# A change to a kernel

A Trainium2 kernel in raw Bass. Each change is traced through the code before it is run; then its result is given, and at the end why.

## The inputs

From the reference program:

~~~python
kernel_name = 'mk_xattn_ffn_d1_seqx_r2_58cb96'
~~~

The reference program's inputs, by name, type and shape:

~~~text
x: float32 [2, 2048, 512]
ctx_768: float32 [2, 77, 384]
L0_xattn_Wq: float32 [512, 512]
L0_xattn_bq: float32 [512]
L0_xattn_Wk: float32 [384, 512]
L0_xattn_bk: float32 [512]
L0_xattn_Wv: float32 [384, 512]
L0_xattn_bv: float32 [512]
L0_xattn_Wo: float32 [512, 512]
L0_xattn_bo: float32 [512]
L0_ffn_U1: float32 [512, 128]
L0_ffn_V1: float32 [128, 2048]
L0_ffn_b1: float32 [2048]
L0_ffn_U2: float32 [2048, 128]
L0_ffn_V2: float32 [128, 512]
L0_ffn_b2: float32 [512]
~~~

## The kernel

This version passes the check below. Parts that the changes do not touch are left out, as marked.

~~~python
import concourse.bass as bass
from concourse import mybir
from contextlib import ExitStack
F32 = mybir.dt.float32
F32R = mybir.dt.float32r
ALU = mybir.AluOpType
ACT = mybir.ActivationFunctionType
AX = mybir.AxisListType
P = 128
B, S, D = 2, 2048, 512
KV, CKV = 77, 384
H = 16
DH = D // H
GH = P // DH
G = H // GH
GW = GH * KV
HKV = H * KV
NCH = -(-HKV // P)
KD = D // P
KC = CKV // P
R, FF = 128, 2048
NFF = FF // P
# ... lines 23 to 25 left out
PAIRS = [(c, g) for g in range(G) for c in range(NCH) if c * P < (g + 1) * GW and (c + 1) * P > g * GW]
NP = len(PAIRS)
TA = 256
NA = B * S // TA
TPB = S // P
TB = 512
UB = TB // P
NB = B * S // TB
def num(j, b, d=0):
    return 2 * j + (b + d)
def there(total, j, b, d):
    return not isinstance(j, int) or 0 <= 2 * j + b + d < total
def shift(j, b, d):
    return j + (b + d) // 2, (b + d) % 2
def is_block(n, j, b):
    return isinstance(j, int) and 2 * j + b == n
def until(eng, sem, value):
    if not isinstance(value, int) or value > 0:
        eng.wait_ge(sem, value)
def pairs(eng, total, body):
    head = 2 if total > 8 else 1
    for j in range(head):
        body(j)
    with eng.Fori(head, total // 2 - 1) as j:
        body(j)
    body(total // 2 - 1)
    body(total // 2)
def xattn_ffn(nc, x, ctx, wq, bq, wk, bk, wv, bv, wo, bo, u1, v1, b1, u2, v2, b2, out):
    x_t = x.rearrange("b (t p) d -> (b t) p d", p=P)
    y_dram = nc.dram_tensor("y_between", [B * S, D], F32).ap()
    y_t = y_dram.rearrange("(t p) d -> t p d", p=P)
    y_b = y_dram.rearrange("(n t p) d -> n p t d", p=P, t=UB)
    out_t = out.rearrange("b (t p) d -> (b t) p d", p=P)
    stack = ExitStack()
    with stack:
        def sb(name, shape, dt=F32):
            return stack.enter_context(nc.sbuf_tensor(name, shape, dt))
        def sem(name):
            return stack.enter_context(nc.semaphore(name))
# ... lines 65 to 67 left out
        kb_t = sb("kblk_r", [P, B * 2 * G * GW], F32R)
        kblk = kb_t[:, :].rearrange("p (b h g w) -> p b h g w", b=B, h=2, g=G)
        vb_t = sb("vblk_r", [P, B * 2 * NP * P], F32R)
        vblk = vb_t[:, :].rearrange("p (b h c n) -> p b h c n", b=B, h=2, c=NP)
# ... lines 72 to 77 left out
        pt = pt_t[:, :].rearrange("p (h c t) -> p h c t", h=2, c=NCH)
        z2t = wqo_r[:, 0:2 * KD * TB].rearrange("p (h k t) -> p h k t", h=2, k=KD)
        u1_r = zt_t[:, 0:2 * KD * R].rearrange("p (h k n) -> p h k n", h=2, k=KD)
        v2_r = zt_t[:, 2 * KD * R:2 * KD * R + 2 * D].rearrange("p (h n) -> p h n", h=2)
# ... lines 82 to 88 stand in the diff
        xb = xs[:, 4 * D:].rearrange("p (s d) -> p s d", s=4)
        ss = sb("ss", [P, 4 * NCH * P])
        sc = ss[:, :].rearrange("p (s w) -> p s w", s=4)
        hg = ss[:, 0:4 * TB].rearrange("p (s t) -> p s t", s=4)
        fw = sb("fw", [P, 2 * FF + KD * R + D])
# ... lines 94 to 97 left out
        wo_f = xb
        vpl_f = fw[:, 0:B * NP * P].rearrange("p (b c n) -> p b c n", b=B, c=NP)
        wk_f = fw[:, B * NP * P:B * NP * P + KC * D].rearrange("p (k n) -> p k n", k=KC)
# ... lines 101 to 105 left out
        v1_f = fw[:, 0:FF]
        u2_f = fw[:, FF:2 * FF].rearrange("p (k n) -> p k n", k=NFF)
        u1_f = fw[:, 2 * FF:2 * FF + KD * R].rearrange("p (k n) -> p k n", k=KD)
        v2_f = fw[:, 2 * FF + KD * R:]
# ... lines 110 to 114 left out
        bq_c, bk_c, b1_c = bias_c[:, 0:G], bias_c[:, G:2 * G], bias_c[:, 2 * G:]
# ... lines 116 to 128 left out
        bank = [stack.enter_context(nc.psum_tensor(f"bank{i}", [P, 512], F32)) for i in range(4, 8)]
        ps_s = stack.enter_context(nc.psum_tensor("ps_s", [P, 4, 512], F32))
        B4, B5, B6, B7 = bank
# ... lines 132 to 135 left out
        y_out = [sem(f"y_out{i}") for i in range(4)]
        in_wk, in_wv, in_wo, in_ctx = (sem(n) for n in ("in_wk", "in_wv", "in_wo", "in_ctx"))
        in_wq = [sem(f"in_wq{i}") for i in range(2)]
        in_bias, in_bv, in_bo, in_b2, bias_turned = (sem(n) for n in ("in_bias", "in_bv", "in_bo", "in_b2", "bias_turned"))
# ... lines 140 to 146 left out
        stats_done, mv_done, var_done, rstd_done, z_done = (
            sem(n) for n in ("stats_done", "mv_done", "var_done", "rstd_done", "z_done"))
# ... lines 149 to 152 left out
        pt_full, pt_hi, pt_lo, pv_full, ot_hi, ot_lo, o_full, xb_done, y_done = (
            sem(n) for n in ("pt_full", "pt_hi", "pt_lo", "pv_full", "ot_hi", "ot_lo", "o_full",
                             "xb_done", "y_done"))
        ffn_hi = [sem(f"ffn_hi_{n}") for n in ("u1", "v1", "v2", "u2")]
        ffn_lo = [sem(f"ffn_lo_{n}") for n in ("u1", "v1", "v2", "u2")]
# ... lines 158 to 161 left out
        z2t_full, z2t_hi, z2t_lo, p1_full, p1_hi, p1_lo = (
            sem(n) for n in ("z2t_full", "z2t_hi", "z2t_lo", "p1_full", "p1_hi", "p1_lo"))
        h_full, h_gelu, h_hi, h_hi_act, h_lo, h_lo_pool, u2_done, q2_hi, q2_lo, o2_full, o2_done = (
            sem(n) for n in ("h_full", "h_gelu", "h_hi", "h_hi_act", "h_lo", "h_lo_pool", "u2_done", "q2_hi", "q2_lo",
                             "o2_full", "o2_done"))
        PASSES = ((0, 0), (0, 1), (1, 0))
        def tile_row(j, b, u):
            return 2 * j + (b * TPB + u)
# ... lines 170 to 178 left out
        def k_heads(b, part):
            for i in range(GH):
                p0 = i * DH
# ... lines 182 to 187 stand in the diff
                return value if isinstance(value, int) else sp.snap(value)
            def load_x(j, b):
                jj, bb = j, b
                for u in range(2):
                    k = 2 * bb + u
                    row = held(tile_row(jj, bb, u))
                    until(sp, z_done, 2 * (2 * jj + bb - 2) + u + 1)
                    sp.dma_start(xa[:, k, :], x_t[row, :, :]).then_inc(in_x[k], 16)
            sp.dma_start(ctx_f, ctx.rearrange("b k c -> k b c")).then_inc(in_ctx, 16)
            load_x(0, 0)
            sp.dma_start(wk_f, wk.rearrange("(k p) n -> p k n", p=P)).then_inc(in_wk, 16)
            for half in range(2):
                sp.dma_start(wq_half(wq_f, half),
                             wq_half(wq.rearrange("(k p) n -> p k n", p=P), half)).then_inc(in_wq[half], 16)
            load_x(0, 1)
            sp.dma_start(wv_f, wv.rearrange("(k p) n -> p k n", p=P)).then_inc(in_wv, 16)
            sp.dma_start(wo_f, wo.rearrange("(k p) n -> p k n", p=P)).then_inc(in_wo, 16)
            load_x(1, 0)
            load_x(1, 1)
            sp.wait_ge(v_copied, 2)
            sp.wait_ge(zeroed, 2)
# ... lines 209 to 213 left out
            def load_ffn():
                sp.wait_ge(vb_lo, B)
                sp.wait_ge(k_full, 1)
                sp.dma_start(v1_f, v1).then_inc(in_ffn, 16)
                sp.dma_start(u2_f, u2.rearrange("(k p) n -> p k n", p=P)).then_inc(in_ffn, 16)
                sp.dma_start(u1_f, u1.rearrange("(k p) n -> p k n", p=P)).then_inc(in_ffn, 16)
                sp.dma_start(v2_f, v2).then_inc(in_ffn, 16)
            def load_y(j, b):
                at, used = held(j + b * (S // TB)), held(UB * (2 * j + b - 1))
                until(sp, z2_done, used)
                until(sp, yb_done, used)
                sp.dma_start(ya[b], y_b[at, :, :, :]).then_inc(in_y[b], 16)
            def body(j):
                for b in range(2):
                    if is_block(0, j, b):
                        sp.wait_ge(wo_lo, 1)
                    if is_block(3, j, b):
# ... lines 231 to 242 stand in the diff
                        sp.wait_ge(z_done, 2 * NA)
                        load_y(0, 0)
                    if is_block(NA, j, b):
                        for k in range(2, 4):
# ... lines 247 to 252 stand in the diff
                            row = held(tile_row(j, b, u))
                            until(sp, y_out[k], 16 * j)
                            sp.dma_start(xb[:, k, :], x_t[row, :, :]).then_inc(in_xb[k], 16)
            pairs(sp, NA, body)
            for k in range(4):
                sp.wait_ge(y_out[k], 16 * (NA // 2))
            def body2(j):
                for b in range(2):
                    if there(NB, j, b, 2):
                        load_y(j + 1, b)
                    if there(NB, j, b, -1):
                        jj, bb = shift(j, b, -1)
                        for t in range(UB):
                            row = held(UB * jj + (bb * TPB + t))
                            sp.wait_ge(o2_done, UB * num(j, b, -1) + t + 1)
# ... lines 268 to 270 left out
            for b in range(2):
                sp.wait_ge(outs[b], 16 * UB * (NB // 2))
        @block.gpsimd
        def _(pool):
# ... lines 275 to 289 left out
            pool.memset(kb_t[:, :].bitcast(F32), 0.0).then_inc(zeroed, 1)
# ... lines 291 to 293 left out
            pool.tensor_tensor(wq_half(wq_r[:, 1, :, :], 1), wq_half(wq_f, 1),
                               wq_half(wq_r[:, 0, :, :], 1).bitcast(F32), ALU.subtract).then_inc(wq_lo_pool, 1)
# ... lines 296 to 298 left out
            pool.tensor_tensor(wo_r[:, 1, :, :], wo_f, wo_r[:, 0, :, :].bitcast(F32),
                               ALU.subtract).then_inc(wo_lo, 1)
            def heads(t, k):
                return t[:, k, 0:HKV].rearrange("p (h w) -> p h w", h=H)
            def subtract_max(j, b, u):
                k = 2 * b + u
                pool.wait_ge(s_max, 2 * num(j, b) + u + 1)
                pool.tensor_tensor(heads(sc, k), heads(sc, k),
                                   smax[:, k, :].unsqueeze(2).broadcast_to([P, H, KV]),
                                   ALU.subtract).then_inc(s_sub, 1)
            def normalise(j, b, u):
                k = 2 * b + u
                pool.wait_ge(s_rec, 2 * num(j, b) + u + 1)
# ... lines 312 to 314 left out
            def x_plus_bo(j, b, u):
                k = 2 * b + u
                if is_block(0, j, b) and u == 0:
                    pool.wait_ge(in_bo, 16)
                pool.wait_ge(in_xb[k], 16 * (j + 1))
                pool.tensor_tensor(xb[:, k, :], xb[:, k, :], bias_row[:, :], ALU.add).then_inc(xb_done, 1)
            def rstd2_of(j, b):
                n = 2 * j + b
                pool.wait_ge(mv2, UB * (n + 1))
                until(pool, z2_done, UB * n)
                pool.tensor_tensor(var_b[:, :, 0], mv_b[:, :, 1], eps_c[:, :], ALU.add).then_inc(var2, 1)
                pool.wait_ge(var2, n + 1)
# ... lines 327 to 332 stand in the diff
                        subtract_max(j, b, 0)
                    if is_block(1, j, b) or is_block(2, j, b):
                        bb = num(j, b, -1)
                        pool.wait_ge(vb_hi, bb + 1)
                        pool.tensor_tensor(vblk[:, bb, 1, :, :], vpl_f[:, bb, :, :],
                                           vblk[:, bb, 0, :, :].bitcast(F32), ALU.subtract).then_inc(vb_lo, 1)
# ... lines 339 to 346 stand in the diff
                        subtract_max(j, b, 1)
                        if not is_block(0, j, b):
                            normalise(j, b, 0)
                    if there(NA, j, b, 3):
# ... lines 351 to 367 stand in the diff
                        if c % 2 and there(NB, j, b, 0):
                            pool.wait_ge(h_hi_act, 8 * num(j, b) + c // 2 + 1)
# ... lines 370 to 375 stand in the diff
                            y_plus_b2(*shift(j, b, 1), c - 12)
            pairs(pool, NB, body2)
        @block.scalar
        def _(act):
            for row, v in ((0, bq), (G, bk), (2 * G, b1)):
                n = v.shape[0] // P
                act.dma_start(bias_f[row:row + n, :], v.rearrange("(g p) -> g p", p=P)).then_inc(in_bias, 16)
            act.dma_start(bias_row[:, :], bv.partition_broadcast(P)).then_inc(in_bv, 16)
            def turned_z(j, b):
                n = 2 * j + b
                for u, bk_ in ((0, B6), (1, B4)):
                    act.wait_ge(zt_full, 2 * n + u + 1)
                    act.activation(zt[:, 0, :, u * P:(u + 1) * P],
                                   bk_[:, :].rearrange("p (k t) -> p k t", k=KD), ACT.Copy).then_inc(zt_hi, 1)
            def q_high(j, b, half):
                n = 2 * j + b
                act.wait_ge(q_full, 2 * n + half + 1)
                for i in range(2):
                    g = 2 * half + i
                    hi = act.activation(qt[:, b, 0, g, :], B4[:, i * TA:(i + 1) * TA], ACT.Identity,
                                        bias=bq_c[:, g:g + 1])
                hi.then_inc(q_hi, 1)
            def k_high(b):
                for dst, src in k_heads(b, 0):
                    last = act.activation(dst, src, ACT.Copy)
                last.then_inc(kb_hi, 1)
            for half in range(2):
                act.wait_ge(in_wq[half], 16)
                act.activation(wq_half(wq_r[:, 0, :, :], half), wq_half(wq_f, half), ACT.Copy).then_inc(wq_hi, 1)
# ... lines 405 to 413 left out
            act.activation(wo_r[:, 0, :, :], wo_f, ACT.Copy).then_inc(wo_hi, 1)
            q_high(0, 0, 1)
            turned_z(0, 1)
            def probs_high(j, b, u, parts):
                s = 2 * (2 * j + b) + u
                for part in parts:
# ... lines 420 to 422 left out
                    act.activation(pt[:, 0, c0:c0 + nch, u * P:(u + 1) * P],
                                   bk_[:, 0:nch * P].rearrange("p (c t) -> p c t", c=nch),
                                   ACT.Copy).then_inc(pt_hi, 1)
            def exponent(j, b, u):
                k = 2 * b + u
                act.wait_ge(s_sub, 2 * num(j, b) + u + 1)
                act.activation(sc[:, k, 0:HKV], sc[:, k, 0:HKV], ACT.Exp).then_inc(s_exp, 1)
            def v_high(b):
                act.activation(vblk[:, b, 0, :, :], vpl_f[:, b, :, :], ACT.Copy).then_inc(vb_hi, 1)
            def heads_high(j, b):
                n = 2 * j + b
                for half, bk_ in ((0, B5), (1, B6)):
                    act.wait_ge(pv_full, 2 * n + half + 1)
# ... lines 436 to 444 stand in the diff
                               z2_bank(j, b, t).rearrange("p (k t) -> p k t", k=KD),
                               ACT.Copy).then_inc(z2t_hi, 1)
            def p1_high(j, b):
                act.wait_ge(p1_full, 2 * j + b + 1)
                act.activation(p1t[:, b, 0, :], p1_bank(j, b)[:, :], ACT.Copy).then_inc(p1_hi, 1)
            def body(j):
                for b in range(2):
                    before, after = there(NA, j, b, -1), there(NA, j, b, 1)
                    for u in range(2):
                        if before:
                            probs_high(*shift(j, b, -1), u, (0, 1))
                        if after:
                            q_high(*shift(j, b, 1), u)
                        if before:
                            probs_high(*shift(j, b, -1), u, (2,))
                        if u == 0 and is_block(1, j, b):
                            act.wait_ge(v_placed, 16 * N_PIECES)
                            v_high(0)
                        if u == 0 and is_block(0, j, b):
                            act.wait_ge(v_copied, 2)
                            act.dma_start(bias_row[:, :], bo.partition_broadcast(P)).then_inc(in_bo, 16)
                        if u == 0 and there(NA, j, b, 0):
                            exponent(j, b, 0)
                    if there(NA, j, b, 2):
                        turned_z(j + 1, b)
                    if is_block(NA - 2, j, b):
                        act.wait_ge(q_full, 2 * NA)
                        act.wait_ge(in_ffn, 4 * 16)
# ... lines 473 to 492 stand in the diff
            def q2_high(j, b):
                act.wait_ge(u2_done, NFF * (2 * j + b + 1))
                act.activation(q2t[:, 0, :], (B4, B5)[b][:, :], ACT.Copy).then_inc(q2_hi, 1)
            def body2(j):
                for b in range(2):
# ... lines 498 to 511 stand in the diff
                                act.wait_ge(h_gelu, n + 1)
                                act.activation(hs[:, c % 4, 0, :], hg[:, c % 4, :], ACT.Copy)\
                                   .then_inc(h_hi_act, 1)
                        if c == 3 and there(NB, j, b, -1):
                            q2_high(*shift(j, b, -1))
                        if c in TURNS and there(NB, j, b, 1):
                            turned_z2(*shift(j, b, 1), TURNS.index(c))
                        if c == 13 and there(NB, j, b, 1):
                            p1_high(*shift(j, b, 1))
            pairs(act, NB, body2)
        @block.vector
        def _(dve):
# ... lines 524 to 532 left out
            def norm_z(j, b):
                n = 2 * j + b
                dve.wait_ge(rstd_done, n + 1)
                for u in range(2):
                    k = 2 * b + u
                    until(dve, zt_full, 2 * n + u - 1)
                    dve.tensor_scalar(z[:, u, :], xa[:, k, :], mv[:, k, 0:1], rstd[:, k:k + 1],
                                      ALU.subtract, ALU.mult).then_inc(z_done, 1)
            def turned_z(j, b):
                n = 2 * j + b
                for u, bk_ in ((0, B6), (1, B4)):
                    dve.wait_ge(zt_hi, 2 * n + u + 1)
                    dve.tensor_tensor(zt[:, 1, :, u * P:(u + 1) * P],
                                      bk_[:, :].rearrange("p (k t) -> p k t", k=KD),
                                      zt[:, 0, :, u * P:(u + 1) * P].bitcast(F32),
                                      ALU.subtract).then_inc(zt_lo, 1)
            def q_low(j, b, half):
                n = 2 * j + b
                dve.wait_ge(q_hi, 2 * n + half + 1)
                for i in range(2):
                    g = 2 * half + i
                    lo = dve.scalar_tensor_tensor(qt[:, b, 1, g, :], B4[:, i * TA:(i + 1) * TA],
                                                  bq_c[:, g:g + 1], qt[:, b, 0, g, :].bitcast(F32),
                                                  ALU.add, ALU.subtract)
                lo.then_inc(q_lo, 1)
            def k_low(b):
                dve.wait_ge(kb_hi, b + 1)
                for (dst, src), (hi, _) in zip(k_heads(b, 1), k_heads(b, 0)):
                    last = dve.tensor_tensor(dst, src, hi.bitcast(F32), ALU.subtract)
                last.then_inc(kb_lo, 1)
# ... lines 563 to 578 left out
            for g in range(G):
                src = ps_s[:, g // 3, (g % 3) * B * KV:(g % 3 + 1) * B * KV]
                last = dve.tensor_scalar(kt_f[:, g, :, :].rearrange("p b w -> p (b w)"), src,
# ... lines 582 to 614 left out
            def probs_low(j, b, u, parts):
                s = 2 * (2 * j + b) + u
                for part in parts:
# ... lines 618 to 620 left out
                    dve.tensor_tensor(pt[:, 1, c0:c0 + nch, u * P:(u + 1) * P],
                                      bk_[:, 0:nch * P].rearrange("p (c t) -> p c t", c=nch),
                                      pt[:, 0, c0:c0 + nch, u * P:(u + 1) * P].bitcast(F32),
                                      ALU.subtract).then_inc(pt_lo, 1)
            def heads_low(j, b):
                n = 2 * j + b
                for half, bk_ in ((0, B5), (1, B6)):
                    dve.wait_ge(ot_hi, 2 * n + half + 1)
                    dve.tensor_tensor(ot[:, 1, 2 * half:2 * half + 2, :],
                                      bk_[:, :].rearrange("p (g t) -> p g t", g=2),
                                      ot[:, 0, 2 * half:2 * half + 2, :].bitcast(F32),
                                      ALU.subtract).then_inc(ot_lo, 1)
            def y_sum(j, b, u):
                k, s = 2 * b + u, 2 * (2 * j + b) + u
                dve.wait_ge(o_full, s + 1)
# ... lines 636 to 645 stand in the diff
                dve.bn_stats(stats_b[:, t, :], ya[b][:, t, :]).then_inc(stats2, 1)
                dve.wait_ge(stats2, n + 1)
                dve.memset(stall[:, :], 0.0)
                dve.bn_aggr(mv_b[:, t, :], stats_b[:, t, :]).then_inc(mv2, 1)
            def norm_z2(j, b, t):
                n = 2 * j + b
                dve.wait_ge(rstd2, n + 1)
                until(dve, z2t_full, UB * (n - 1) + t + 1)
                dve.tensor_scalar(z2[:, t, :], ya[b][:, t, :], mv_b[:, t, 0:1], rstd_b[:, t, :],
                                  ALU.subtract, ALU.mult).then_inc(z2_done, 1)
            def turned_z2(j, b, t):
                dve.wait_ge(z2t_hi, UB * (2 * j + b) + t + 1)
                dve.tensor_tensor(z2t[:, 1, :, t * P:(t + 1) * P],
                                  z2_bank(j, b, t).rearrange("p (k t) -> p k t", k=KD),
                                  z2t[:, 0, :, t * P:(t + 1) * P].bitcast(F32),
                                  ALU.subtract).then_inc(z2t_lo, 1)
            def p1_low(j, b):
# ... lines 663 to 668 stand in the diff
                    for u in range(2):
                        if here:
                            clip(j, b, u)
                        if before:
                            probs_low(*shift(j, b, -1), u, (0,))
                        if is_block(0, j, b) and u == 1:
# ... lines 675 to 679 left out
                        if u == 0 and is_block(0, j, b):
                            v_sum(1)
                            for k in range(4):
                                last = dve.memset(sc[:, k, HKV:], 0.0)
                            last.then_inc(pad_zero, 1)
                        if u == 1 and here and not is_block(0, j, b):
                            sums(j, b, 0)
                        if after and not (is_block(0, j, b) and u == 1):
                            q_low(*shift(j, b, 1), u)
                        if before:
                            probs_low(*shift(j, b, -1), u, (2,))
                        if u == 0 and is_block(0, j, b):
# ... lines 692 to 699 stand in the diff
                            for t in range(UB):
                                norm_z2(0, 0, t)
                    if there(NA, j, b, 2):
                        turned_z(j + 1, b)
                    if is_block(NA - 2, j, b):
                        for t in range(UB):
                            norm_stats2(0, 0, t)
# ... lines 707 to 724 stand in the diff
                dve.tensor_tensor(q2t[:, 1, :], (B4, B5)[b][:, :], q2t[:, 0, :].bitcast(F32),
                                  ALU.subtract).then_inc(q2_lo, 1)
            def out_sum(j, b, t):
                n = UB * (2 * j + b) + t
                dve.wait_ge(o2_full, n + 1)
                dve.wait_ge(yb_done, n + 1)
# ... lines 731 to 753 stand in the diff
                            turned_z2(*shift(j, b, 1), TURNS.index(c))
                        if c in DOWNS and there(NB, j, b, -1):
                            out_sum(*shift(j, b, -1), DOWNS.index(c))
                        if c in (7, 8, 9, 10) and there(NB, j, b, 2):
                            norm_stats2(j + 1, b, c - 7)
                        if c in (12, 13, 14, 15) and there(NB, j, b, 2):
                            norm_z2(j + 1, b, c - 12)
                        if c == 13 and there(NB, j, b, 1):
                            p1_low(*shift(j, b, 1))
            pairs(dve, NB, body2)
        @block.tensor
        def _(pe):
            def product(ps, lhs, rhs, first=True, last=True):
                for i, (a, c) in enumerate(PASSES):
                    mm = pe.matmul(ps, lhs(a), rhs(c), start=first and i == 0,
                                   stop=last and i == len(PASSES) - 1)
                return mm
            def turn_z(j, b):
                n = 2 * j + b
                for u, bk_ in ((0, B6), (1, B4)):
# ... lines 774 to 781 left out
                    for k in range(KD):
                        last = pe.transpose(bk_[:, k * P:(k + 1) * P], z[:, u, k * P:(k + 1) * P],
                                            ident[:, :])
                    last.then_inc(zt_full, 1)
            def project_q(j, b, half):
# ... lines 787 to 790 left out
                for i in range(2):
                    g = 2 * half + i
                    for k in range(KD):
                        last = product(B4[:, i * TA:(i + 1) * TA],
                                       lambda a: wq_r[:, a, k, g * P:(g + 1) * P],
                                       lambda a: zt[:, a, k, :], k == 0, k == KD - 1)
                last.then_inc(q_full, 1)
            def scores(j, b, u):
# ... lines 799 to 801 left out
                for g in range(G):
                    last = product(ps_s[:, g, 0:GW], lambda a: qt[:, b, a, g, u * P:(u + 1) * P],
                                   lambda a: kblk[:, b, a, g, :])
                last.then_inc(s_full, 1)
            def turn_probs(j, b, u, parts):
                k, n = 2 * b + u, 2 * j + b
                s = 2 * n + u
                for part in parts:
# ... lines 810 to 825 left out
                    for c in range(4 * part, min(4 * part + 4, NCH)):
                        last = pe.transpose(bk_[:, (c % 4) * P:(c % 4 + 1) * P],
                                            sc[:, k, c * P:(c + 1) * P], ident[:, :])
                    last.then_inc(pt_full, 1)
            def weigh_values(j, b):
                n = 2 * j + b
                pe.wait_ge(pt_lo, 6 * n + 6)
                for half, bk_ in ((0, B5), (1, B6)):
                    if half and (not isinstance(j, int) or n + 3 < NA):
                        pe.wait_ge(zt_lo, 2 * (n + 3) + 1)
                    for i in range(2):
                        g = 2 * half + i
                        mine = [(q, c) for q, (c, gg) in enumerate(PAIRS) if gg == g]
                        for q, c in mine:
                            last = product(bk_[:, i * TA:(i + 1) * TA], lambda a: vblk[:, b, a, q, :],
                                           lambda a: pt[:, a, c, :], q == mine[0][0], q == mine[-1][0])
                    last.then_inc(pv_full, 1)
            def project_out(j, b, u):
# ... lines 844 to 846 left out
                for k in range(KD):
                    last = product(B7[:, :], lambda a: ot[:, a, k, u * P:(u + 1) * P],
                                   lambda a: wo_r[:, a, k, :], k == 0, k == KD - 1)
                last.then_inc(o_full, 1)
            def turn_z2(j, b, t):
                n = 2 * j + b
                pe.wait_ge(z2_done, UB * n + t + 1)
                if is_block(0, j, b):
                    until(pe, z2t_lo, t - 1)
                elif t == 0:
                    until(pe, p1_lo, n)
                else:
                    pe.wait_ge(z2t_lo, UB * n + t)
                for k in range(KD):
                    last = pe.transpose(z2_bank(j, b, t)[:, k * P:(k + 1) * P], z2[:, t, k * P:(k + 1) * P],
                                        ident[:, :])
                last.then_inc(z2t_full, 1)
            def project_u1(j, b):
                n = 2 * j + b
                pe.wait_ge(z2t_lo, UB * (n + 1))
                for k in range(KD):
                    last = product(p1_bank(j, b)[:, :], lambda a: u1_r[:, a, k, :], lambda a: z2t[:, a, k, :],
                                   k == 0, k == KD - 1)
                last.then_inc(p1_full, 1)
            def v_product(b):
                for k in range(KC):
                    last = pe.matmul((B5, B7)[b][0:KV, :], ctxt_f[:, k, b, :], wv_f[:, k, :],
                                     start=k == 0, stop=k == KC - 1)
                last.then_inc(v_full, 1)
# ... lines 876 to 881 left out
            for k in range(KC):
                for b in range(B):
                    o = (k * B + b) * KV
                    last = pe.transpose(B7[:, o:o + KV], ctx_f[:, b, k * P:(k + 1) * P], ident[0:KV, 0:KV])
            last.then_inc(ctx_turned, 1)
# ... lines 887 to 892 left out
            for g in range(G):
                for k in range(KC):
                    last = pe.matmul(ps_s[:, g // 3, (g % 3) * B * KV:(g % 3 + 1) * B * KV],
# ... lines 896 to 898 left out
            last.then_inc(k_full, 1)
# ... lines 900 to 902 left out
            pe.wait_ge(in_wv, 16)
            v_product(0)
            pe.wait_ge(wq_lo_pool, 1)
# ... lines 906 to 911 stand in the diff
                    for u in range(2):
                        if is_block(1, j, b) and u == 0:
                            pe.wait_ge(kb_lo, 2)
                        if here:
                            scores(j, b, u)
                        if is_block(0, j, b) and u == 0:
                            v_product(1)
                        if before:
# ... lines 920 to 925 stand in the diff
                            turn_probs(*shift(j, b, -1), u, (2,))
                        if there(NA, j, b, -2):
                            if isinstance(j, int) and num(j, b, -2) == 0 and u == 0:
                                pe.wait_ge(wo_lo, 1)
                                pe.wait_ge(v_copied, 2)
                            project_out(j - 1, b, u)
                    if there(NA, j, b, 2):
# ... lines 933 to 956 stand in the diff
                    pe.wait_ge(h_lo_pool, 8 * n + (c + 1) // 2)
                else:
# ... lines 959 to 979 stand in the diff
                        if c < 3 and there(NB, j, b, -1):
                            project_u2(*shift(j, b, -1), NFF + c - 3)
                        if c in TURNS and there(NB, j, b, 1):
                            turn_z2(*shift(j, b, 1), TURNS.index(c))
                        if c in DOWNS and there(NB, j, b, -1):
                            project_v2(*shift(j, b, -1), DOWNS.index(c))
                        if c == 12 and there(NB, j, b, 1):
                            project_u1(*shift(j, b, 1))
            pairs(pe, NB, body2)
# ... lines 989 to 1005 left out
~~~

## The check

Each version is built for the chip and then run in the instruction-level simulator with its race detector on. The run must end, and the outputs must be finite and agree with the reference within bounds. A version can fail by a data race, a semaphore race, a deadlock, NaN or inf, wrong values, a read of memory that it has not written, or a refusal by the build. The simulator fills memory that was never written with NaN and refuses most reads of bytes that still belong to an earlier tile. The race detector takes semaphore waits and drains, with what follows from them, as order. Queue order serves between TensorE's matmuls and transposes, except in the row-tile case below; on another engine it does not order a compute instruction's write after an earlier compute instruction's read, whatever the distance. It also counts as data races, when nothing orders them, two engines on one PSUM bank and 32-partition quadrant, reads included; two matmuls from different row tiles of one tiling mode into one bank and quadrant; and two Pool instructions in which different Q7 cores both read or both write the same 16 partitions, the cores being counted from each operand's start partition. A wait on an engine's compute instruction covers its earlier compute instructions. Most reads of SBUF or PSUM bytes last written under another tensor's name are refused, padding included.

## Change 1, to the kernel above

~~~diff
--- before.py
+++ after.py
@@ -82,7 +82,9 @@
         v1_r = kb_t[:, 0:2 * FF].rearrange("p (h n) -> p h n", h=2)
         p1t = qt_t[:, 0:4 * TB].rearrange("p (b h t) -> p b h t", b=2, h=2)
         q2t = qt_t[:, 4 * TB:6 * TB].rearrange("p (h t) -> p h t", h=2)
-        u2_r = vb_t[:, 0:2 * NFF * R].rearrange("p (h k n) -> p h k n", h=2, k=NFF)
+        u2_parts = [vb_t[:, 0:2 * NP * R].rearrange("p (h k n) -> p h k n", h=2, k=NP),
+                    kb_t[:, 2 * FF:2 * FF + 2 * (NFF - NP) * R].rearrange("p (h k n) -> p h k n", h=2, k=NFF - NP)]
+        u2_at = lambda h, k: u2_parts[k // NP][:, h, k % NP, :]
         hs = pt_t[:, 0:8 * TB].rearrange("p (s h t) -> p s h t", s=4, h=2)
         xs = sb("xs", [P, 8 * D])
         xa = xs[:, 0:4 * D].rearrange("p (s d) -> p s d", s=4)
@@ -182,6 +184,9 @@
                 yield (kblk[p0:p0 + DH, b, part, :, i * KV:(i + 1) * KV], kt_f[p0:p0 + DH, :, b, :])
         wq_half = lambda w, half: w[:, :, half * D // 2:(half + 1) * D // 2]
         TURNS, DOWNS = (4, 6, 8, 10), (5, 7, 9, 11)
+        EARLY = 4
+        def early(j, b, c):
+            return is_block(0, j, b) and c < EARLY
         @block.sync
         def _(sp):
             def held(value):
@@ -231,12 +236,6 @@
                         load_ffn()
                     if there(NA, j, b, 3) and not is_block(0, j, b):
                         load_x(*shift(j, b, 3))
-                    if there(NA, j, b, -2):
-                        for u in range(2):
-                            k = 2 * b + u
-                            row = held(tile_row(j - 1, b, u))
-                            sp.wait_ge(y_done, 2 * num(j, b, -2) + u + 1)
-                            sp.dma_start(y_t[row, :, :], xb[:, k, :]).then_inc(y_out[k], 16)
                     if is_block(NA - 2, j, b):
                         for k in range(2):
                             sp.wait_ge(y_out[k], 16 * (TB // TA))
@@ -247,6 +246,12 @@
                             sp.wait_ge(y_out[k], 16 * (TB // TA))
                         sp.wait_ge(ffn_lo[1], 1)
                         load_y(0, 1)
+                    if there(NA, j, b, -2):
+                        for u in range(2):
+                            k = 2 * b + u
+                            row = held(tile_row(j - 1, b, u))
+                            sp.wait_ge(y_done, 2 * num(j, b, -2) + u + 1)
+                            sp.dma_start(y_t[row, :, :], xb[:, k, :]).then_inc(y_out[k], 16)
                     if there(NA, j, b, 0):
                         for u in range(2):
                             k = 2 * b + u
@@ -327,6 +332,8 @@
                 pool.tensor_tensor(rstd_b[:, :, 0], var_b[:, :, 0], mhalf[:, :], ALU.pow).then_inc(rstd2, 1)
             def body(j):
                 for b in range(2):
+                    if is_block(NA - 1, j, b):
+                        rstd2_of(0, 0)
                     if there(NA, j, b, -1):
                         normalise(*shift(j, b, -1), 1)
                     if there(NA, j, b, 0):
@@ -339,8 +346,6 @@
                     if there(NA, j, b, -1):
                         x_plus_bo(*shift(j, b, -1), 0)
                         x_plus_bo(*shift(j, b, -1), 1)
-                    if is_block(NA - 1, j, b):
-                        rstd2_of(0, 0)
                     if is_block(0, j, b):
                         normalise(0, 0, 0)
                     if there(NA, j, b, 0):
@@ -351,17 +356,17 @@
                         rstd_of(*shift(j, b, 3))
             pairs(pool, NA, body)
             def y_plus_b2(j, b, t):
+                if is_block(0, j, b) and t == 0:
+                    pool.wait_ge(in_b2, 16)
+                    pool.wait_ge(ffn_lo[3], 1)
+                if is_block(1, j, b) and t == 0:
+                    for k in range(4):
+                        pool.wait_ge(y_out[k], 16 * (NA // 2))
                 if t == 0:
                     pool.wait_ge(in_y[b], 16 * (j + 1))
                     until(pool, outs[b], 16 * UB * j)
                 pool.tensor_tensor(yb[b][:, t, :], ya[b][:, t, :], bias_row[:, :], ALU.add).then_inc(yb_done, 1)
-            pool.wait_ge(in_b2, 16)
-            pool.wait_ge(ffn_lo[3], 1)
-            for t in range(UB):
-                y_plus_b2(0, 0, t)
             rstd2_of(0, 1)
-            for k in range(4):
-                pool.wait_ge(y_out[k], 16 * (NA // 2))
             def body2(j):
                 for b in range(2):
                     for c in range(NFF):
@@ -370,6 +375,8 @@
                             pool.tensor_tensor(hs[:, c % 4, 1, :], hg[:, c % 4, :],
                                                hs[:, c % 4, 0, :].bitcast(F32), ALU.subtract)\
                                 .then_inc(h_lo_pool, 1)
+                        if c in (4, 5, 6, 7) and is_block(0, j, b):
+                            y_plus_b2(0, 0, c - 4)
                         if c == 11 and there(NB, j, b, 2):
                             rstd2_of(j + 1, b)
                         if c in (12, 13, 14, 15) and there(NB, j, b, 1):
@@ -436,9 +443,11 @@
                     act.activation(ot[:, 0, 2 * half:2 * half + 2, :],
                                    bk_[:, :].rearrange("p (g t) -> p g t", g=2), ACT.Copy).then_inc(ot_hi, 1)
             def ffn_high(i):
-                hi, src = ((u1_r[:, 0, :, :], u1_f), (v1_r[:, 0, :], v1_f), (v2_r[:, 0, :], v2_f),
-                           (u2_r[:, 0, :, :], u2_f))[i]
-                act.activation(hi, src, ACT.Copy).then_inc(ffn_hi[i], 1)
+                for hi, src in ([(u1_r[:, 0, :, :], u1_f)], [(v1_r[:, 0, :], v1_f)], [(v2_r[:, 0, :], v2_f)],
+                                [(u2_parts[0][:, 0, :, :], u2_f[:, 0:NP, :]),
+                                 (u2_parts[1][:, 0, :, :], u2_f[:, NP:, :])])[i]:
+                    last = act.activation(hi, src, ACT.Copy)
+                last.then_inc(ffn_hi[i], 1)
             def turned_z2(j, b, t):
                 act.wait_ge(z2t_full, UB * (2 * j + b) + t + 1)
                 act.activation(z2t[:, 0, :, t * P:(t + 1) * P],
@@ -473,20 +482,35 @@
                         ffn_high(0)
                         ffn_high(2)
                     if is_block(NA - 1, j, b):
+                        turned_z2(0, 0, 0)
+                        turned_z2(0, 0, 1)
+                    if there(NA, j, b, 0):
+                        exponent(j, b, 1)
+                    if is_block(NA - 1, j, b):
                         act.wait_ge(s_full, 2 * NA)
                         ffn_high(1)
-                        for t in range(UB):
-                            turned_z2(0, 0, t)
-                    if there(NA, j, b, 0):
-                        exponent(j, b, 1)
                     if is_block(1, j, b):
                         v_high(1)
+                    if is_block(NA, j, b):
+                        for c in range(EARLY):
+                            gelu(0, 0, c)
                     if before:
                         heads_high(*shift(j, b, -1))
                     if is_block(NA - 1, j, b):
+                        turned_z2(0, 0, 2)
+                        turned_z2(0, 0, 3)
+                        ffn_high(3)
                         p1_high(0, 0)
-                    if is_block(NA, j, b):
-                        ffn_high(3)
+            def gelu(j, b, c):
+                n = NFF * num(j, b) + c
+                act.wait_ge(h_full, n + 1)
+                if not isinstance(j, int) or n >= 4:
+                    if c % 2:
+                        act.wait_ge(h_lo_pool, 8 * num(j, b) + (c + 1) // 2 - 2)
+                    else:
+                        act.wait_ge(h_lo, 8 * num(j, b) + c // 2 - 1)
+                act.activation(hg[:, c % 4, :], ps_s[:, c % 4, :], ACT.Gelu_apprx_tanh,
+                               bias=b1_c[:, c:c + 1]).then_inc(h_gelu, 1)
             pairs(act, NA, body)
             act.wait_ge(xb_done, 2 * NA)
             act.dma_start(bias_row[:, :], b2.partition_broadcast(P)).then_inc(in_b2, 16)
@@ -498,14 +522,8 @@
                     for c in range(NFF):
                         if there(NB, j, b, 0):
                             n = NFF * num(j, b) + c
-                            act.wait_ge(h_full, n + 1)
-                            if not isinstance(j, int) or n >= 4:
-                                if c % 2:
-                                    act.wait_ge(h_lo_pool, 8 * num(j, b) + (c + 1) // 2 - 2)
-                                else:
-                                    act.wait_ge(h_lo, 8 * num(j, b) + c // 2 - 1)
-                            act.activation(hg[:, c % 4, :], ps_s[:, c % 4, :], ACT.Gelu_apprx_tanh,
-                                           bias=b1_c[:, c:c + 1]).then_inc(h_gelu, 1)
+                            if not early(j, b, c):
+                                gelu(j, b, c)
                             if c % 2:
                                 if not isinstance(j, int) or n >= 4:
                                     act.wait_ge(u2_done, n - 3)
@@ -636,10 +654,14 @@
                 dve.wait_ge(xb_done, s + 1)
                 dve.tensor_tensor(xb[:, k, :], B7[:, :], xb[:, k, :], ALU.add).then_inc(y_done, 1)
             def ffn_low(i):
-                lo, src, hi = ((u1_r[:, 1, :, :], u1_f, u1_r[:, 0, :, :]), (v1_r[:, 1, :], v1_f, v1_r[:, 0, :]),
-                               (v2_r[:, 1, :], v2_f, v2_r[:, 0, :]), (u2_r[:, 1, :, :], u2_f, u2_r[:, 0, :, :]))[i]
                 dve.wait_ge(ffn_hi[i], 1)
-                dve.tensor_tensor(lo, src, hi.bitcast(F32), ALU.subtract).then_inc(ffn_lo[i], 1)
+                for lo, src, hi in ([(u1_r[:, 1, :, :], u1_f, u1_r[:, 0, :, :])],
+                                    [(v1_r[:, 1, :], v1_f, v1_r[:, 0, :])],
+                                    [(v2_r[:, 1, :], v2_f, v2_r[:, 0, :])],
+                                    [(u2_parts[0][:, 1, :, :], u2_f[:, 0:NP, :], u2_parts[0][:, 0, :, :]),
+                                     (u2_parts[1][:, 1, :, :], u2_f[:, NP:, :], u2_parts[1][:, 0, :, :])])[i]:
+                    last = dve.tensor_tensor(lo, src, hi.bitcast(F32), ALU.subtract)
+                last.then_inc(ffn_lo[i], 1)
             def norm_stats2(j, b, t):
                 n = UB * (2 * j + b) + t
                 dve.wait_ge(in_y[b], 16 * (j + 1))
@@ -663,6 +685,15 @@
                 dve.wait_ge(p1_hi, 2 * j + b + 1)
                 dve.tensor_tensor(p1t[:, b, 1, :], p1_bank(j, b)[:, :], p1t[:, b, 0, :].bitcast(F32),
                                   ALU.subtract).then_inc(p1_lo, 1)
+            def h_split(j, b, c):
+                n = NFF * num(j, b) + c
+                dve.wait_ge(h_gelu, n + 1)
+                if not isinstance(j, int) or n >= 4:
+                    dve.wait_ge(u2_done, n - 3)
+                dve.tensor_copy(hs[:, c % 4, 0, :], hg[:, c % 4, :]).then_inc(h_hi, 1)
+                dve.wait_ge(h_hi, 8 * num(j, b) + c // 2 + 1)
+                dve.tensor_tensor(hs[:, c % 4, 1, :], hg[:, c % 4, :],
+                                  hs[:, c % 4, 0, :].bitcast(F32), ALU.subtract).then_inc(h_lo, 1)
             def body(j):
                 for b in range(2):
                     here, before, after = there(NA, j, b, 0), there(NA, j, b, -1), there(NA, j, b, 1)
@@ -692,8 +723,12 @@
                             sums(0, 0, 0)
                         if u == 0 and there(NA, j, b, 2):
                             norm_z(j + 1, b)
+                        if is_block(NA, j, b) and u == 0:
+                            ffn_low(3)
                         if there(NA, j, b, -2):
                             y_sum(j - 1, b, u)
+                        if is_block(NA + 1, j, b) and u == 0:
+                            h_split(0, 0, 2)
                         if there(NA, j, b, 3):
                             norm_stats(*shift(j, b, 3), u)
                         if u == 0 and is_block(NA - 1, j, b):
@@ -707,18 +742,23 @@
                         ffn_low(0)
                         ffn_low(2)
                     if is_block(NA - 1, j, b):
-                        for t in range(UB):
-                            turned_z2(0, 0, t)
+                        turned_z2(0, 0, 0)
+                        turned_z2(0, 0, 1)
                     if here:
                         sums(j, b, 1)
                     if is_block(NA - 1, j, b):
                         ffn_low(1)
+                    if is_block(NA, j, b):
+                        for t in range(UB):
+                            norm_stats2(0, 1, t)
                     if before:
                         heads_low(*shift(j, b, -1))
                     if is_block(NA - 1, j, b):
+                        turned_z2(0, 0, 2)
+                        turned_z2(0, 0, 3)
                         p1_low(0, 0)
                     if is_block(NA, j, b):
-                        ffn_low(3)
+                        h_split(0, 0, 0)
             pairs(dve, NA, body)
             def q2_low(j, b):
                 dve.wait_ge(q2_hi, 2 * j + b + 1)
@@ -731,23 +771,13 @@
                 dve.tensor_tensor(yb[b][:, t, :], B7[:, :], yb[b][:, t, :],
                                   ALU.add).then_inc(o2_done, 1)
             for t in range(UB):
-                norm_stats2(0, 1, t)
-            for t in range(UB):
                 norm_z2(0, 1, t)
             def body2(j):
                 for b in range(2):
                     for c in range(NFF):
                         if there(NB, j, b, 0):
-                            n = NFF * num(j, b) + c
-                            if c % 2 == 0:
-                                dve.wait_ge(h_gelu, n + 1)
-                                if not isinstance(j, int) or n >= 4:
-                                    dve.wait_ge(u2_done, n - 3)
-                                dve.tensor_copy(hs[:, c % 4, 0, :], hg[:, c % 4, :]).then_inc(h_hi, 1)
-                                dve.wait_ge(h_hi, 8 * num(j, b) + c // 2 + 1)
-                                dve.tensor_tensor(hs[:, c % 4, 1, :], hg[:, c % 4, :],
-                                                  hs[:, c % 4, 0, :].bitcast(F32), ALU.subtract)\
-                                    .then_inc(h_lo, 1)
+                            if c % 2 == 0 and not early(j, b, c):
+                                h_split(j, b, c)
                         if c == 3 and there(NB, j, b, -1):
                             q2_low(*shift(j, b, -1))
                         if c in TURNS and there(NB, j, b, 1):
@@ -906,6 +936,14 @@
             project_q(0, 0, 1)
             turn_z(0, 1)
             pe.wait_ge(kb_lo, 1)
+            def hidden(j, b, c):
+                n = 2 * j + b
+                if c == 0:
+                    pe.wait_ge(p1_lo, n + 1)
+                if not isinstance(j, int) or NFF * n + c >= 4:
+                    pe.wait_ge(h_gelu, NFF * n + c - 3)
+                product(ps_s[:, c % 4, :], lambda a: v1_r[:, a, c * P:(c + 1) * P],
+                        lambda a: p1t[:, b, a, :]).then_inc(h_full, 1)
             def body(j):
                 for b in range(2):
                     here, before, after = there(NA, j, b, 0), there(NA, j, b, -1), there(NA, j, b, 1)
@@ -920,6 +958,10 @@
                             if isinstance(j, int) and num(j, b, -1) == 0 and u == 0:
                                 pe.wait_ge(pad_zero, 1)
                             turn_probs(*shift(j, b, -1), u, (0, 1))
+                        if is_block(NA, j, b):
+                            if u == 0:
+                                pe.wait_ge(ffn_lo[1], 1)
+                            hidden(0, 0, u)
                         if after:
                             project_q(*shift(j, b, 1), u)
                         if before:
@@ -933,24 +975,22 @@
                         turn_z(j + 1, b)
                     if is_block(NA - 1, j, b):
                         pe.wait_ge(s_clip, 2 * NA)
-                        for t in range(UB):
-                            turn_z2(0, 0, t)
+                        turn_z2(0, 0, 0)
+                        turn_z2(0, 0, 1)
+                    if is_block(NA, j, b):
+                        hidden(0, 0, 2)
                     if before:
                         if isinstance(j, int) and num(j, b, -1) < B:
                             pe.wait_ge(vb_lo, num(j, b, -1) + 1)
                         weigh_values(*shift(j, b, -1))
                     if is_block(NA - 1, j, b):
+                        turn_z2(0, 0, 2)
+                        turn_z2(0, 0, 3)
                         pe.wait_ge(ffn_lo[0], 1)
                         project_u1(0, 0)
+                    if is_block(NA, j, b):
+                        hidden(0, 0, 3)
             pairs(pe, NA, body)
-            def hidden(j, b, c):
-                n = 2 * j + b
-                if c == 0:
-                    pe.wait_ge(p1_lo, n + 1)
-                if not isinstance(j, int) or NFF * n + c >= 4:
-                    pe.wait_ge(h_gelu, NFF * n + c - 3)
-                product(ps_s[:, c % 4, :], lambda a: v1_r[:, a, c * P:(c + 1) * P],
-                        lambda a: p1t[:, b, a, :]).then_inc(h_full, 1)
             def project_u2(j, b, c):
                 n = 2 * j + b
                 if c % 2:
@@ -959,21 +999,22 @@
                     pe.wait_ge(h_lo, 8 * n + c // 2 + 1)
                 if c == 0:
                     until(pe, q2_lo, n - 1)
-                product((B4, B5)[b][:, :], lambda a: u2_r[:, a, c, :], lambda a: hs[:, c % 4, a, :],
+                product((B4, B5)[b][:, :], lambda a: u2_at(a, c), lambda a: hs[:, c % 4, a, :],
                         c == 0, c == NFF - 1).then_inc(u2_done, 1)
             def project_v2(j, b, t):
                 n = 2 * j + b
                 pe.wait_ge(q2_lo, n + 1)
+                if is_block(0, j, b) and t == 0:
+                    pe.wait_ge(ffn_lo[2], 1)
+                    pe.wait_ge(y_done, 2 * NA)
                 until(pe, o2_done, UB * n + t)
                 product(B7[:, :], lambda a: q2t[:, a, t * P:(t + 1) * P],
                         lambda a: v2_r[:, a, :]).then_inc(o2_full, 1)
-            for i in range(1, 4):
-                pe.wait_ge(ffn_lo[i], 1)
-            pe.wait_ge(y_done, 2 * NA)
+            pe.wait_ge(ffn_lo[3], 1)
             def body2(j):
                 for b in range(2):
                     for c in range(NFF):
-                        if there(NB, j, b, 0):
+                        if there(NB, j, b, 0) and not early(j, b, c):
                             hidden(j, b, c)
                         if c >= 3 and there(NB, j, b, 0):
                             project_u2(j, b, c - 3)
~~~

### Trace

**Step 1, the hunks in order.**
- `u2_r` becomes `u2_parts`: part 0 in `vb_t`, part 1 in `kb_t` from 2*FF. `u2_at` indexes them.
- `EARLY`, `early`: hidden chunks 0 to 3 of FFN block 0.
- SP: the y store of block n-2 moves below the two `load_y` calls.
- Pool: `rstd2_of(0, 0)` moves to the top of block 15. `y_plus_b2(0,0,t)` moves into `body2` at c = 4..7. Its waits on `in_b2`, `ffn_lo[3]` and `y_out` move inside it.
- ACT: `ffn_high(3)` goes to block 15, `turned_z2` is split 2+2, and `gelu` is a function with four early calls in block 16.
- DVE: `ffn_low(3)` goes to the u=0 part of block 16, `norm_stats2(0,1,t)` into block 16, `h_split` 0 and 2 into blocks 16 and 17.
- PE: `hidden(0,0,0..3)` in block 16, `turn_z2` split 2+2. The waits on `ffn_lo[2]` and `y_done` move into `project_v2`.

**Step 2, sizes of the u2 parts.** GW = 308 and NCH = 10. PAIRS counts 3, 3, 4, 3 chunks for g = 0..3, so NP = 13. `vb_t` has 2*2*13*128 = 6656 columns. Part 0 takes 2*13*128 = 3328, exactly `vblk` of b=0. Part 1 takes 2*3*128 = 768 columns, 4096 to 4864, of the 4928 in `kb_t`. `v1_r` ends at 4096, so nothing overlaps. `u2_at` for c = 12 gives part 0 row 12, and c = 13 gives part 1 row 0. The sources `u2_f[:, 0:NP, :]` and `u2_f[:, NP:, :]` match in shape.

**Step 3, is the old content still read when u2 is split?** NA = 16, and block n has b = n % 2. Block 15 runs `weigh_values` for n = 14, the last reader of `vblk` b=0. ACT calls `heads_high` for 14 first, with `act.wait_ge(pv_full, 2 * n + half + 1)` reaching 30, then `ffn_high(3)`. `weigh_values` of 15 reads columns from 3328 up, which part 0 leaves alone. For part 1 the last `kblk` reader is `scores(15)`, and `act.wait_ge(s_full, 2 * NA)` stands earlier on ACT. `ffn_low(3)` waits on `ffn_hi[3]`, set by the second copy, and that covers the first. `ffn_lo[3]` covers both subtracts for PE and Pool.

**Step 4, SP order.** In block 14, `load_y(0,0)` needs `z_done` 32, produced by `norm_z` in DVE block 13, and `y_out[0..1]` 32, from stores of n = 0 and 2. Neither needs the store of n = 12. In block 16, `load_y(0,1)` needs `ffn_lo[1]` (DVE block 15) and two stores of n = 1 and 3. Every store of n ≤ 13 is issued by then. The delayed store of 14 is awaited only later, so no ring forms.

**Step 5, block 15 as a ring of engines.** Pool begins with `rstd2_of(0,0)`, which needs `mv2` 4 from DVE block 14. That part of DVE stands before `sums(14,1)` and asks nothing of Pool block 15. DVE `norm_z2` then needs `rstd2` 1. PE turns 0 and 1 need `s_clip` 32 and `z2_done`. ACT does `turned_z2` 0, 1, `exponent(15,1)`, `ffn_high(1)`, `heads_high(14)`, `turned_z2` 2, 3, `ffn_high(3)`, `p1_high`. DVE does lows 0, 1, `sums`, `ffn_low(1)`, `heads_low(14)`, lows 2, 3, `p1_low`: the same order. PE turn 2 waits `z2t_lo` 1 and turn 3 waits 2, both given before `heads_low`. No cycle. The definition of `z2_bank` is left out. The printed pipeline had no `z2t_lo` wait before `weigh_values`, and the new order still has `project_u1` wait `z2t_lo` 4.

Does `turned_z2` before `s_full` overwrite live bytes? `z2t` is columns 0 to 4096 of `wqo_r`, the size of `wq_r`, last read by `project_q(15)`. `act.wait_ge(q_full, 2 * NA)` in block 14 closes it.

**Step 6, early hidden and gelu in block 16.** `hidden(0,0,0)` waits `ffn_lo[1]` and `p1_lo` 1. The latter follows `s_clip` 32 and the p1 and z2 reads, so `ps_s` banks 0..3 are free. No `h_gelu` wait applies below 4. ACT takes all four gelus before `heads_high(15)`. `hidden(0,0,3)` is issued after `weigh_values(15)`, which waits `pt_lo` 96. On ACT in block 16 that needs only `probs_high`, placed before the gelus, so `h_full` 4 arrives.

`hg` is `ss[:, 0:2048]`. `sc` slots are 1280 wide, so it covers slots 0 and 1, both of b=0. Block 15's probabilities lie in slots 2 and 3, from 2560. The last reads of slots 0 and 1, `turn_probs` of 14, precede `h_full` on PE.

**Step 7, `h_split` in `pt_t`.** `hs` lies over `pt`. Queue order on DVE does not order the write after earlier reads, so a semaphore path is needed: `heads_low(15)` waits `ot_hi`, which follows `pv_full`, which follows PE's wait on `pt_lo` 96. `h_split(0,0,0)` comes after that, needs `h_gelu` 1 and waits `h_hi` 1 on itself. `h_split(0,0,2)` waits `h_hi` 2. In `body2`, `gelu` 4 waits `h_lo` 1, `gelu` 5 waits `h_lo_pool` 1, and `hidden` 4 waits `h_gelu` 1. Counts agree.

**Step 8, `norm_stats2(0,1,t)` before `heads_low(15)`.** It writes `stats_b` and `mv_b`, the latter earlier read by `norm_z2(0,0,t)` and Pool. DVE's `turned_z2(0,0,3)` waited `z2t_hi` 4, which follows `z2t_full` 4 and so `z2_done` 4. `rstd2` 1 was also waited. Its `in_y[1]` comes from SP block 16, which needs nothing of DVE past `ffn_low(1)`.

**Step 9, Pool in `body2`.** `rstd2_of(0,1)` needs `mv2` 8 and `z2_done` 4, both given. SP `load_y(1,0)` now waits `yb_done` 4 from Pool at c = 7. DVE waits for that load at c = 7. Pool c = 7 needs `h_hi_act` 4, thus ACT's copy 7: `h_gelu` 8 and `u2_done` 4. PE issues `project_u2(3)` at c = 6 with `h_lo_pool` 2. `turn_z2(0,1,1)` there needs `z2t_lo` 5, given by DVE at c = 4. Nothing asks for DVE past c = 6. `y_plus_b2(0,1,0)` at c = 12 is reached with integer (0,1), so `is_block(1, j, b)` takes the `y_out` 128 waits.

**Step 10, the removed `y_done` wait on PE.** Before `project_v2`, PE writes B4 (`project_u2(0,0,0)`, after `h_lo` 1, hence after `heads_low(15)`) and the turned z2, after `z2_done` 5. `norm_z2(0,1,0)` follows every `y_sum` on DVE, so that wait covers them. B7 itself is guarded by `pe.wait_ge(y_done, 2 * NA)` at t = 0, with `ffn_lo[2]` beside it.

**Step 11, weighing.** No fault was found. The left-out definitions of `z2_bank`, `p1_bank`, `ya`, `yb` and `z2` leave a small doubt about overlays. The riskiest new access is `h_split(0,0,0)` writing `pt_t` during block 16; `dve.wait_ge(ot_hi, 2 * n + half + 1)` in `heads_low(15)` closes it. The forecast is that the version passes.

Verdict before the run: it passes the check (chance of passing: 86 in 100).

### Result

The version failed with a data race.

~~~text
RaceCondition: Single-core race (core 0)
WRITE(xs) without proper synchronization with prior op READ(xs) which is DVE instruction #479, but this WRITE is only synchronized with DVE instructions through #478. The current op is SDMA packets on HWDGE queue of SP (qSPDynamicHW) engines 0,1,2,3,4,5,6,7,8,9,10,11,12,13,14,15 (#120 on engine 0).
Prior Instruction I-2526 : DVE BNStats wait:S[z_done]>=R[DVE_tmp_2523] out=[dt.float32@stats_set+6:[[24, 128], [1, 6]]] in=[dt.float32@xs_set+512:[[4096, 128], [1, 512]]]  update:S[stats_done]++1
Current Instruction I-284 :  SP DMACopy wait:S[z_done]>=32 out=[dt.float32@xs_set:[[4096, 128], [512, 4], [1, 512]]] in=[dt.float32@y_between_set:[[512, 128], [65536, 4], [1, 512]]] queue=qSPDynamicHW mode=Copy oob_is_err=True cce_op=AluOpType.bypass single_packet=False ant_dge_precooked=True  update:S[in_y0]+=16
~~~

## Trying a fix

The SP write is `load_y(0, 0)`, waiting `z_done` 32; the read is a DVE `bn_stats` of `xa` slot 1, with a register wait count. `Fori(2, 7)` includes j = 6, b = 1, where `there` is true for a non-integer j, so block 13 also loads and takes statistics for a nonexistent block 16. `norm_z` of 15 gives `z_done` 32 at u = 0; at u = 1 the surplus statistics follow `y_sum(11, 1)`. SP's wait for `y_done` 24 reaches only that sum, likely #478. Previously the store of block 12 waited for `y_done` 25 and 26 before `load_y(0, 0)`; moving the store below removed that order. The load needs an event after #479. `y_done` 25, from DVE block 14, supplies it without moving the store back. Slots 2 and 3 get no surplus load.

~~~diff
--- before.py
+++ after.py
@@ -241,4 +241,5 @@
                             sp.wait_ge(y_out[k], 16 * (TB // TA))
                         sp.wait_ge(z_done, 2 * NA)
+                        sp.wait_ge(y_done, 2 * (NA - 4) + 1)
                         load_y(0, 0)
                     if is_block(NA, j, b):
~~~

`y_done` 25 comes from `y_sum(12, 0)` in DVE block 14, after every statistic of block 13; those statistics likely waited for the surplus loads, so these are ordered too. The sum needs the block 12 input already issued by SP and nothing of `load_y(0, 0)`, and the earlier version waited even for 26 there, so no deadlock is expected. The remaining risk is a second fault in the early FFN work, hidden by this one. Chance of passing: 82 in 100.

The patched version passed the check.

The run confirms that `y_done` 25 orders `load_y(0, 0)` after the extra statistics. The patch cures the fault; it was not run on a chip. The load gives up its overlap with DVE work up to `y_sum(12, 0)`, but still precedes the store of block 12. The surplus block 16 load and statistics still run; keeping them from being issued is another place to mend. That the statistics wait for the surplus loads was guessed from left-out lines.

## Why change 1 failed

The rule, from code and message: a write to `xa` must be ordered after the last DVE read of it. `z_done` 32 is that point only if no later `norm_stats` exists, and one does. Before the change, the wait in the store of block 12 protected the load.

On a chip the reported read feeds statistics that no printed `norm_z` uses.

The trace in hindsight. Step 4 went wrong. It tested the moved store only for a ring: "Neither needs the store of n = 12." It asked whether `load_y(0, 0)` could start, never what the store's `sp.wait_ge(y_done, ...)` had ordered before the load overwrote `xa`. It took `z_done` 32 as the end of `xa`'s use without listing the DVE readers after it.

The printed code showed them. `return not isinstance(j, int) or ...` is True throughout the `Fori`, and 2*6 + 1 + 3 = 16 is not below NA. In DVE's `body`, `norm_stats` stands after `norm_z` and, at each u, after `y_sum`.

Step 5 also holds a false remark, which did not decide the run: the old order did have `z2t_lo` waits before `weigh_values`, since `until(pe, z2t_lo, t - 1)` in `turn_z2` waits on 1 and 2 at t = 2 and 3, and all four turns stood before it. The patched version keeps the splits and early work of steps 5 to 10.

To carry over. When a semaphore wait, here that of a store, moves below a DMA on the same issuing engine, list what that wait ordered for the bytes that the DMA reads or writes, and run the last dynamic-loop trip with numbers wherever a bounds guard is always true for a register index.
